# Residual add of a per-sample, subject-selected channel-mixing matrix product

A Trainium2 kernel in Tile, and a series of changes to it. Each change is traced through the code, then its result is given.

The kernel treats 128 images of 128 channels by 1024 columns as 32 tiles of four, held in twelve SBUF buffers `xs`, and each tile is worked in two pairs numbered by `j`. ScalarE issues the loads, GpSimd copies each image's weight matrix out of `w_all` into one of four `ws` buffers, TensorE multiplies into one of two PSUM buffers, VectorE adds the product to the image in place, and SyncE issues the stores. The chain per pair is ordered by `s_copied`, `s_product` and `s_added`, each of which rises by one per pair. Every buffer has one semaphore per half, `s_pair[k][h]`, which counts 16 per load into the half and 16 per store that ends in it, except tile 0's first store, which counts on `s_first`, and the store of the very last image; `loaded` gives the count at which a half may be read and `emptied` the count at which its buffer may be refilled.

## The reference

~~~python
import numpy as np
import jax
import jax.numpy as jnp
def _softmax(x, axis=-1):
    return jax.nn.softmax(x, axis=axis)
def _gelu(x):
    return jax.nn.gelu(x, approximate=True)
def _silu(x):
    return jax.nn.silu(x)
def _sigmoid(x):
    return jax.nn.sigmoid(x)
def _layernorm(x, axis=-1, eps=1e-05):
    m = jnp.mean(x, axis=axis, keepdims=True)
    v = jnp.var(x, axis=axis, keepdims=True)
    return (x - m) / jnp.sqrt(v + eps)
def _scatter_add(tgt, idx, src, axis=0):
    return tgt.at[idx].add(src)
def _segment_sum(src, seg, n):
    return jax.ops.segment_sum(src, seg, n)
kernel_name = 'mk_cond_resid_d1_seqx_r2_f87d8e'
def setup_inputs(seed: int=0):
    np.random.seed(seed)
    _w = jnp.asarray
    def _rec_inputs():
        import jax
        import jax.numpy as jnp
        _rk = jax.random.key(seed)
        x = -7.109e-05 + 0.9999 * jax.random.normal(jax.random.fold_in(_rk, 1), (128, 128, 1024), jnp.float32)
        _lenS = 128 - jax.random.randint(jax.random.fold_in(_rk, 7), (128,), 0, max(1, 128 // 4) + 1, jnp.int32)
        _lenS2 = 128 - jax.random.randint(jax.random.fold_in(_rk, 8), (128,), 0, max(1, 128 // 4) + 1, jnp.int32)
        itok_B_0_7 = jax.random.randint(jax.random.fold_in(_rk, 11), (128,), 0, 8, jnp.int32)
        return (x, itok_B_0_7)
    x, itok_B_0_7 = _rec_inputs()
    def _L0_cond_setup():
        import jax, jax.numpy as jnp
        import numpy as np
        B, C, D, T, N_SUBJECTS = (128, 128, 128, 1024, 8)
        key = jax.random.key(seed)
        kx, ks, kw = jax.random.split(key, 3)
        x = jax.random.normal(kx, (B, C, T), dtype=jnp.float32)
        subjects = jax.random.randint(ks, (B,), 0, N_SUBJECTS, dtype=jnp.int64)
        weights = jax.random.normal(kw, (N_SUBJECTS, C, D), dtype=jnp.float32) * (1.0 / C ** 0.5)
        return {'x': x, 'subjects': subjects, 'weights': weights}
    _L0_cond_all = _L0_cond_setup()
    _L0_cond_in = {k: v for k, v in _L0_cond_all.items() if k in ('weights',)}
    del _L0_cond_all
    return {'x': x, 'itok_B_0_7': itok_B_0_7, 'L0_cond_weights': _L0_cond_in['weights']}
def reference(x, itok_B_0_7, L0_cond_weights):
    import jax
    import jax.numpy as jnp
    def _L0_cond_ref(x, subjects, weights):
        import jax, jax.numpy as jnp
        import numpy as np
        B, C, D, T, N_SUBJECTS = (128, 128, 128, 1024, 8)
        w = weights[subjects]
        out = jnp.einsum('bct,bcd->bdt', x, w)
        return out
    x = x + _L0_cond_ref(x, itok_B_0_7, L0_cond_weights)
    return x
_drawn_inputs = setup_inputs
def setup_inputs(seed=0):
    import zlib
    import numpy as np
    out = dict(_drawn_inputs(seed))
    spreads = {}
    factors = {}
    for name, (base, spread) in spreads.items():
        noise = np.random.default_rng([zlib.crc32(name.encode()), seed]).standard_normal(out[name].shape)
        drawn = base * np.exp(spread * noise) if base else spread * noise
        out[name] = jnp.asarray(drawn.astype(out[name].dtype))
    for name, factor in factors.items():
        out[name] = (out[name] * factor).astype(out[name].dtype)
    return out
~~~

## The kernel

This version passes the check below.

~~~python
from contextlib import ExitStack
import concourse.bass as bass
import concourse.tile as tile
from concourse import mybir
from concourse._compat import with_exitstack
F32 = mybir.dt.float32
I32 = mybir.dt.int32
ALU = mybir.AluOpType
G = 2
H = 2
N = 512
SLOTS = 12
W_SLOTS = 4
P_SLOTS = 2
R = 16
DMA = 16
IDLE = 3
ROWS = 4
QUEUES = {mybir.EngineType.SP: "qSPDynamicHW", mybir.EngineType.Activation: "qActDynamicHW"}
def transfer(nc, engine, out, in_):
    later, nc._always_lower_symbolic_ap = nc._always_lower_symbolic_ap, False
    ins, outs = engine.lower_ap_dma(in_), engine.lower_ap_dma(out)
    nc._always_lower_symbolic_ap = later
    return engine.add_instruction(
        mybir.InstDMACopy(
            name=nc.get_next_instruction_name(),
            engine=engine.engine,
            ins=ins,
            outs=outs,
            mode="Copy",
            cce_op=ALU.bypass,
            queue=QUEUES[engine.engine],
        )
    )
@with_exitstack
def kernel_body(
    ctx: ExitStack,
    tc: tile.TileContext,
    x: bass.AP,
    subjects: bass.AP,
    weights: bass.AP,
    out: bass.AP,
):
    nc = tc.nc
    B, C, T = x.shape
    S, _, D = weights.shape
    NT = B // (G * H)
    def sbuf(name, *shape, dtype=F32):
        return ctx.enter_context(nc.sbuf_tensor(name, list(shape), dtype)).ap()
    given, near, wrap, index = (
        sbuf(name, 1, B, dtype=I32) for name in ("given", "near", "wrap", "index")
    )
    w_all = sbuf("w_all", C, S, D)
    ws = [sbuf(f"w{i}", C, 1, D) for i in range(W_SLOTS)]
    zeros = sbuf("zeros", C, N)
    xs = [sbuf(f"x{i}", C, H * G, T) for i in range(SLOTS)]
    ps = [
        ctx.enter_context(nc.psum_tensor(f"ps{i}", [D, G, T], F32)).ap() for i in range(P_SLOTS)
    ]
    s_given = tc.alloc_semaphore("s_given")
    s_wall = tc.alloc_semaphore("s_wall")
    s_index = tc.alloc_semaphore("s_index")
    s_zeros = tc.alloc_semaphore("s_zeros")
    s_copied = tc.alloc_semaphore("s_copied")
    s_product = tc.alloc_semaphore("s_product")
    s_added = tc.alloc_semaphore("s_added")
    s_pair = [[tc.alloc_semaphore(f"s_pair{i}_{h}") for h in range(H)] for i in range(SLOTS)]
    s_first = tc.alloc_semaphore("s_first")
    def emptied(i, h):
        turns = i // SLOTS
        return (DMA * G + (DMA if h == H - 1 else 0)) * turns
    def loaded(i, q):
        h = q // G
        return s_pair[i % SLOTS][h], emptied(i, h) + DMA * G
    def load(engine, i, q):
        k, h = i % SLOTS, q // G
        transfer(
            nc,
            engine,
            xs[k][:, q, :],
            x[i * H * G + q].rearrange("(a r) t -> a (r t)", r=ROWS),
        ).then_inc(s_pair[k][h], DMA)
    def store(i, q0, q1):
        k, b = i % SLOTS, i * H * G
        transfer(
            nc,
            nc.sync,
            out[b + q0 : b + q1].rearrange("g d t -> d g t"),
            xs[k][:, q0:q1, :].rearrange("d (o g) t -> d o (g t)", g=min(G, q1 - q0)),
        ).then_inc(s_first if i == 0 and q1 == G else s_pair[k][(q1 - 1) // G], DMA)
    with tc.tile_critical():
        nc.sync.dma_start(given, subjects.rearrange("(o b) -> o b", o=1)).then_inc(s_given, DMA)
        nc.vector.memset(zeros, 0.0).then_inc(s_zeros, 1)
        nc.tensor.wait_ge(s_zeros, 1)
        for _ in range(IDLE):
            nc.tensor.matmul(
                ps[P_SLOTS - 1][:, G - 1, :N], zeros[:, :D], zeros, start=True, stop=True
            )
        nc.vector.wait_ge(s_given, DMA)
        nc.vector.tensor_scalar(near, given, -S, S - 1, ALU.max, ALU.min).then_inc(s_index, 1)
        nc.vector.wait_ge(s_index, 1)
        nc.vector.tensor_scalar(wrap, near, 0, S, ALU.is_lt, ALU.mult).then_inc(s_index, 1)
        nc.vector.wait_ge(s_index, 2)
        nc.vector.tensor_tensor(index, near, wrap, ALU.add).then_inc(s_index, 1)
        nc.gpsimd.wait_ge(s_index, 3)
        nc.scalar.dma_start(w_all, weights.rearrange("s c d -> c s d")).then_inc(s_wall, DMA)
        for i in range(NT):
            k = i % SLOTS
            if i == SLOTS:
                nc.scalar.wait_ge(s_first, DMA)
            if i >= SLOTS:
                nc.scalar.wait_ge(s_pair[k][H - 1], emptied(i, H - 1))
            for q in range(H * G):
                load(nc.scalar, i, q)
        for j in range(NT * H):
            i, q0, q1 = j // H, j % H * G, (j % H + 1) * G
            k = i % SLOTS
            p = ps[j % P_SLOTS]
            ahead = j < P_SLOTS
            if ahead:
                nc.tensor.wait_ge(*loaded(i, q0))
            for q in range(q0, q1):
                b = i * H * G + q
                if b % R == 0:
                    _, subject = nc.values_load_multi_w_load_instructions(
                        index[0:1, b : b + R],
                        engines=[mybir.EngineType.Pool],
                        min_val=0,
                        max_val=S - 1,
                        skip_runtime_bounds_check_because="the index is clamped on the chip above",
                    )
                if b == 0:
                    nc.gpsimd.wait_ge(s_wall, DMA)
                if not ahead and q == q0:
                    nc.gpsimd.wait_ge(s_added, j - P_SLOTS + 1)
                copy = nc.gpsimd.tensor_copy(
                    ws[b % W_SLOTS], w_all[:, bass.ds(subject[b % R], 1), :]
                )
                if not ahead and q == q0:
                    copy.wait_op(*loaded(i, q0), "sem-ge")
            copy.then_inc(s_copied, 1)
            nc.tensor.wait_ge(s_copied, j + 1)
            for q in range(q0, q1):
                for t in range(0, T, N):
                    mm = nc.tensor.matmul(
                        p[:, q % G, t : t + N],
                        ws[(i * H * G + q) % W_SLOTS][:, 0, :],
                        xs[k][:, q, t : t + N],
                        start=True,
                        stop=True,
                    )
            mm.then_inc(s_product, 1)
            mine = xs[k][:, q0:q1, :]
            nc.vector.wait_ge(s_product, j + 1)
            nc.vector.tensor_tensor(
                mine, p, mine, ALU.add
            ).then_inc(s_added, 1)
            if i == 0 or q1 == H * G or i == NT - 1:
                nc.sync.wait_ge(s_added, j + 1)
                store(i, q0 if i in (0, NT - 1) else 0, q1 - (b == B - 1))
    with tc.tile_critical() as waits:
        for i in range(NT - SLOTS, NT):
            nc.scalar.wait_ge(s_pair[i % SLOTS][H - 1], emptied(i + SLOTS, H - 1))
        nc.scalar.wait_ge(s_pair[(NT - 1) % SLOTS][0], emptied(NT - 1 + SLOTS, 0) + DMA)
    last = nc.sync.dma_start(out[B - 1], xs[(NT - 1) % SLOTS][:, H * G - 1, :])
    tc.add_manual_dep(
        last.ins,
        waits.name,
        mybir.DependencyInfo(mybir.DependencyClass.NoSync, mybir.DependencyReason.SCHED_ONLY),
        reason="the end of the program waits for it",
    )
_INS = ["x", "itok_B_0_7", "L0_cond_weights"]
_OUTS = [((128, 128, 1024), "float32")]
def kernel(**inputs):
    import numpy as _np
    import concourse.bacc as _bacc
    import concourse.tile as _tile
    from concourse import mybir as _mybir
    from concourse.bass_utils import run_bass_kernel_spmd as _run
    nc = _bacc.Bacc("TRN2", target_bir_lowering=False, num_devices=1)
    arrays, args = {}, []
    for name in _INS:
        a = _np.ascontiguousarray(inputs[name])
        arrays[f"in_{name}_dram"] = a
        args.append(nc.dram_tensor(f"in_{name}_dram", a.shape, _mybir.dt.from_np(a.dtype), kind="ExternalInput").ap())
    for i, (shape, dtype) in enumerate(_OUTS):
        dt = _mybir.dt.from_np(_np.dtype(dtype))
        args.append(nc.dram_tensor(f"out_{i}_dram", shape, dt, kind="ExternalOutput").ap())
    with _tile.TileContext(nc) as tc:
        kernel_body(tc, *args)
    r = _run(nc, [arrays], core_ids=[0])
    return r.results[0]["out_0_dram"]
~~~

## The check

Each version is built for the chip and then run in the instruction-level simulator with its race detector on. The run must end, and the outputs must be finite and agree with the reference within bounds. A version can fail by a data race (a PSUM bank conflict among them), a semaphore race, a deadlock, NaN or inf, wrong values, a read of memory that it has not written, or a refusal by the build. The simulator fills memory that was never written with NaN and refuses most reads of bytes that still belong to an earlier tile. Tile gives a tile its slot at its first write; tiles of one tag take their slots in the order in which the code first writes them, while other ready work may be reordered; a deadlock over slots is found when the kernel is built.

## Change 1, to the kernel above

~~~diff
--- before.py
+++ after.py
@@ -16,6 +16,9 @@
 DMA = 16
 IDLE = 3
 ROWS = 4
+SPARE = (6, 1, 4)
+SPARED = (16, 48)
+SPARED_BITS = 0x5C
 QUEUES = {mybir.EngineType.SP: "qSPDynamicHW", mybir.EngineType.Activation: "qActDynamicHW"}
 def transfer(nc, engine, out, in_):
     later, nc._always_lower_symbolic_ap = nc._always_lower_symbolic_ap, False
@@ -50,6 +53,8 @@
     given, near, wrap, index = (
         sbuf(name, 1, B, dtype=I32) for name in ("given", "near", "wrap", "index")
     )
+    rows = sbuf("rows", C, 1, dtype=I32)
+    mark = sbuf("mark", C, 1, dtype=I32)
     w_all = sbuf("w_all", C, S, D)
     ws = [sbuf(f"w{i}", C, 1, D) for i in range(W_SLOTS)]
     zeros = sbuf("zeros", C, N)
@@ -65,6 +70,9 @@
     s_product = tc.alloc_semaphore("s_product")
     s_added = tc.alloc_semaphore("s_added")
     s_pair = [[tc.alloc_semaphore(f"s_pair{i}_{h}") for h in range(H)] for i in range(SLOTS)]
+    s_rows = tc.alloc_semaphore("s_rows")
+    s_gathered = tc.alloc_semaphore("s_gathered")
+    s_spared = tc.alloc_semaphore("s_spared")
     s_first = tc.alloc_semaphore("s_first")
     def emptied(i, h):
         turns = i // SLOTS
@@ -80,6 +88,22 @@
             xs[k][:, q, :],
             x[i * H * G + q].rearrange("(a r) t -> a (r t)", r=ROWS),
         ).then_inc(s_pair[k][h], DMA)
+    def load_spared(engine, i, q):
+        k, h = i % SLOTS, q // G
+        for p, landed in zip(SPARED, (s_pair[k][h], s_spared)):
+            transfer(nc, engine, xs[k][p : p + 4, q, :], x[i * H * G + q, p : p + 4, :]).then_inc(
+                landed, DMA
+            )
+    def gather(i, q):
+        nc.gpsimd.wait_ge(s_rows, 4)
+        nc.gpsimd.indirect_dma_start(
+            xs[i % SLOTS][:, q, :],
+            None,
+            x.rearrange("b c t -> (b c) t"),
+            bass.IndirectOffsetOnAxis(ap=rows, axis=0),
+            bounds_check=B * C - 1,
+            oob_is_err=False,
+        ).then_inc(s_gathered, DMA)
     def store(i, q0, q1):
         k, b = i % SLOTS, i * H * G
         transfer(
@@ -102,6 +126,15 @@
         nc.vector.tensor_scalar(wrap, near, 0, S, ALU.is_lt, ALU.mult).then_inc(s_index, 1)
         nc.vector.wait_ge(s_index, 2)
         nc.vector.tensor_tensor(index, near, wrap, ALU.add).then_inc(s_index, 1)
+        nc.gpsimd.iota(rows, [[0, 1]], base=(SPARE[0] * H * G + SPARE[1]) * C, channel_multiplier=1).then_inc(
+            s_rows, 1
+        )
+        nc.vector.wait_ge(s_rows, 1)
+        nc.vector.tensor_scalar(mark, rows, SPARED_BITS, None, ALU.bitwise_and).then_inc(s_rows, 1)
+        nc.vector.wait_ge(s_rows, 2)
+        nc.vector.tensor_scalar(mark, mark, SPARED[0], B * C, ALU.is_equal, ALU.mult).then_inc(s_rows, 1)
+        nc.vector.wait_ge(s_rows, 3)
+        nc.vector.tensor_tensor(rows, rows, mark, ALU.add).then_inc(s_rows, 1)
         nc.gpsimd.wait_ge(s_index, 3)
         nc.scalar.dma_start(w_all, weights.rearrange("s c d -> c s d")).then_inc(s_wall, DMA)
         for i in range(NT):
@@ -111,7 +144,7 @@
             if i >= SLOTS:
                 nc.scalar.wait_ge(s_pair[k][H - 1], emptied(i, H - 1))
             for q in range(H * G):
-                load(nc.scalar, i, q)
+                (load_spared if (i, q) == SPARE[:2] else load)(nc.scalar, i, q)
         for j in range(NT * H):
             i, q0, q1 = j // H, j % H * G, (j % H + 1) * G
             k = i % SLOTS
@@ -131,6 +164,9 @@
                     )
                 if b == 0:
                     nc.gpsimd.wait_ge(s_wall, DMA)
+                if (i, q) == SPARE[:2]:
+                    nc.gpsimd.wait_ge(s_gathered, DMA)
+                    nc.gpsimd.wait_ge(s_spared, DMA)
                 if not ahead and q == q0:
                     nc.gpsimd.wait_ge(s_added, j - P_SLOTS + 1)
                 copy = nc.gpsimd.tensor_copy(
@@ -139,6 +175,8 @@
                 if not ahead and q == q0:
                     copy.wait_op(*loaded(i, q0), "sem-ge")
             copy.then_inc(s_copied, 1)
+            if j == SPARE[2]:
+                gather(*SPARE[:2])
             nc.tensor.wait_ge(s_copied, j + 1)
             for q in range(q0, q1):
                 for t in range(0, T, N):
~~~

The change brings image 1 of tile 6 into `xs[6]` with two four-partition transfers from `load_spared` and a GpSimd indirect gather whose `rows` put those partitions out of bounds. Two things are to be checked: whether the writes of `gather` and `load_spared` into `xs[6][:, 1, :]` need no ordering between them, and whether the waits on `s_gathered`, `s_spared` and `s_pair[6][0]` cover every byte the matmul reads.

`gather` names `xs[i % SLOTS][:, q, :]` as its destination: all 128 partitions of image 1 in `xs[6]`. `load_spared` writes partitions 16–19 and 48–51 of the same image from ScalarE's queue. Inside `gather`, GpSimd waits only for `s_rows` at 4, which counts the index arithmetic. No line before the gather makes it wait for `s_pair[6][0]` or `s_spared`. The Trainium skill, "DMA: Bandwidth & Descriptors", states that only a waited completion semaphore orders two DMAs. The two writes to `xs[6]` are unordered, which is a data race. It is met with the transfer counted on `s_pair[6][0]`, and the one counted on `s_spared` overlaps in the same way.

For the reads, `s_pair[6][0]` gets 16 from image 0 and 16 from the first small transfer, and `loaded(6, 0)` asks for 32. GpSimd also waits for 16 on `s_gathered` and on `s_spared` before image 1's weight copy, so the matmul is covered.

`rows` is 3200 + p, plus 16384 on the eight marked partitions. With `oob_is_err=False` those rows are dropped, so the stored bytes are disjoint. The detector judges the declared destination.

Verdict: it fails with a data race.

Result: the version failed with a data race.

~~~text
RaceCondition: Single-core race (core 0)
WRITE(x6) without proper synchronization with prior op WRITE(x6) that updates s_pair6_0 to 32, but this WRITE only waited on s_pair6_0 >= 0. Both are SDMA packets (numbered per (queue, engine) ring, over the whole run, in the order their producers registered them): prior is packets on HWDGE queue of Activation (qActDynamicHW) engines 0,1,2,3 (#26 on engine 0); current is packets on SWDGE queue 0 (qPoolDynamic) engines 0,1,2,3,4,5,6,7,8,9,10,11,12,13,14,15 (#0 on engine 0): different DMA queues, and nothing but a waited semaphore orders packets across queues. Remedy: wait the earlier DMA's sema [cut]
[cut]
~~~

## Change 2, to the kernel above

~~~diff
--- before.py
+++ after.py
@@ -16,6 +16,9 @@
 DMA = 16
 IDLE = 3
 ROWS = 4
+SPARE = (11, 3, 19)
+SPARED = (16, 48)
+SPARED_BITS = 0x5C
 QUEUES = {mybir.EngineType.SP: "qSPDynamicHW", mybir.EngineType.Activation: "qActDynamicHW"}
 def transfer(nc, engine, out, in_):
     later, nc._always_lower_symbolic_ap = nc._always_lower_symbolic_ap, False
@@ -50,6 +53,8 @@
     given, near, wrap, index = (
         sbuf(name, 1, B, dtype=I32) for name in ("given", "near", "wrap", "index")
     )
+    rows = sbuf("rows", C, 1, dtype=I32)
+    mark = sbuf("mark", C, 1, dtype=I32)
     w_all = sbuf("w_all", C, S, D)
     ws = [sbuf(f"w{i}", C, 1, D) for i in range(W_SLOTS)]
     zeros = sbuf("zeros", C, N)
@@ -65,13 +70,17 @@
     s_product = tc.alloc_semaphore("s_product")
     s_added = tc.alloc_semaphore("s_added")
     s_pair = [[tc.alloc_semaphore(f"s_pair{i}_{h}") for h in range(H)] for i in range(SLOTS)]
+    s_rows = tc.alloc_semaphore("s_rows")
+    s_gathered = tc.alloc_semaphore("s_gathered")
+    s_spared = [tc.alloc_semaphore(f"s_spared{p}") for p in SPARED]
     s_first = tc.alloc_semaphore("s_first")
     def emptied(i, h):
         turns = i // SLOTS
-        return (DMA * G + (DMA if h == H - 1 else 0)) * turns
+        counted = (DMA * G + (DMA if h == H - 1 else 0)) * turns
+        return counted - (DMA if turns and (i % SLOTS, h) == (SPARE[0], SPARE[1] // G) else 0)
     def loaded(i, q):
         h = q // G
-        return s_pair[i % SLOTS][h], emptied(i, h) + DMA * G
+        return s_pair[i % SLOTS][h], emptied(i, h) + DMA * (G - ((i, h) == (SPARE[0], SPARE[1] // G)))
     def load(engine, i, q):
         k, h = i % SLOTS, q // G
         transfer(
@@ -80,6 +89,23 @@
             xs[k][:, q, :],
             x[i * H * G + q].rearrange("(a r) t -> a (r t)", r=ROWS),
         ).then_inc(s_pair[k][h], DMA)
+    def load_spared(engine, i, q):
+        for p, landed in zip(SPARED, s_spared):
+            transfer(nc, engine, xs[i % SLOTS][p : p + 4, q, :], x[i * H * G + q, p : p + 4, :]).then_inc(
+                landed, DMA
+            )
+    def gather(i, q):
+        nc.gpsimd.wait_ge(s_rows, 4)
+        for landed in s_spared:
+            nc.gpsimd.wait_ge(landed, DMA)
+        nc.gpsimd.indirect_dma_start(
+            xs[i % SLOTS][:, q, :],
+            None,
+            x.rearrange("b c t -> (b c) t"),
+            bass.IndirectOffsetOnAxis(ap=rows, axis=0),
+            bounds_check=B * C - 1,
+            oob_is_err=False,
+        ).then_inc(s_gathered, DMA)
     def store(i, q0, q1):
         k, b = i % SLOTS, i * H * G
         transfer(
@@ -102,6 +128,15 @@
         nc.vector.tensor_scalar(wrap, near, 0, S, ALU.is_lt, ALU.mult).then_inc(s_index, 1)
         nc.vector.wait_ge(s_index, 2)
         nc.vector.tensor_tensor(index, near, wrap, ALU.add).then_inc(s_index, 1)
+        nc.gpsimd.iota(rows, [[0, 1]], base=(SPARE[0] * H * G + SPARE[1]) * C, channel_multiplier=1).then_inc(
+            s_rows, 1
+        )
+        nc.vector.wait_ge(s_rows, 1)
+        nc.vector.tensor_scalar(mark, rows, SPARED_BITS, None, ALU.bitwise_and).then_inc(s_rows, 1)
+        nc.vector.wait_ge(s_rows, 2)
+        nc.vector.tensor_scalar(mark, mark, SPARED[0], B * C, ALU.is_equal, ALU.mult).then_inc(s_rows, 1)
+        nc.vector.wait_ge(s_rows, 3)
+        nc.vector.tensor_tensor(rows, rows, mark, ALU.add).then_inc(s_rows, 1)
         nc.gpsimd.wait_ge(s_index, 3)
         nc.scalar.dma_start(w_all, weights.rearrange("s c d -> c s d")).then_inc(s_wall, DMA)
         for i in range(NT):
@@ -111,7 +146,7 @@
             if i >= SLOTS:
                 nc.scalar.wait_ge(s_pair[k][H - 1], emptied(i, H - 1))
             for q in range(H * G):
-                load(nc.scalar, i, q)
+                (load_spared if (i, q) == SPARE[:2] else load)(nc.scalar, i, q)
         for j in range(NT * H):
             i, q0, q1 = j // H, j % H * G, (j % H + 1) * G
             k = i % SLOTS
@@ -131,6 +166,8 @@
                     )
                 if b == 0:
                     nc.gpsimd.wait_ge(s_wall, DMA)
+                if (i, q) == SPARE[:2]:
+                    nc.gpsimd.wait_ge(s_gathered, DMA)
                 if not ahead and q == q0:
                     nc.gpsimd.wait_ge(s_added, j - P_SLOTS + 1)
                 copy = nc.gpsimd.tensor_copy(
~~~

The change routes image 3 of tile 11 through `load_spared`, defines a GpSimd `gather` for its other partitions, adds a wait on `s_gathered`, and adjusts the counts in `emptied` and `loaded`. Two things are to be checked: whether an issued instruction raises `s_gathered` to the `DMA` that GpSimd waits for, and whether the counts in `emptied` and `loaded` match the increments on `s_pair[11][1]`.

`s_gathered` is incremented in one place, the `.then_inc(s_gathered, DMA)` inside `gather`. The diff defines `gather` and `SPARE`, whose third entry 19 no line uses, and no line calls the function. The semaphore stays at 0. At pair 23, after the copy for image 2 of tile 11, `(i, q) == SPARE[:2]` holds and GpSimd waits for 16 there without end.

The increment of `s_copied` for pair 23 hangs on image 3's copy, so the count stays at 23. TensorE waits for 24, VectorE waits for `s_product` at 24, and SyncE waits for `s_added` at 24 before storing tile 11.

On `s_pair[11][1]`, the load of image 2 gives 16, which equals `loaded(11, 2)`. The store would make it 32, which equals `emptied(23, 1)` = 48 - 16, so the counts match. ScalarE nevertheless waits for that 32 before tile 23, because the store is never issued. All five engines are parked. The 120 partitions of image 3 that only `gather` would fill are a second fault, but TensorE stops before reading them.

Verdict: it deadlocks.

Result: the version deadlocked.

~~~text
DeadlockException: Deadlock detected!
simulate(): machine quiescent with 52 timeline(s) still parked — deadlock:
  core 0 I-184: parked on SemWait { wait: SyncWait { sync_type: semaphore, id: 130, ant_name: Some("s_pair11_1"), wait_mode: sem_ge_imm, wait_value: Some(32), wait_reg: None }, receive_overhead_ns: 4 }
  core 0 I-2107: parked on SemWait { wait: SyncWait { sync_type: semaphore, id: 132, ant_name: Some("s_gathered"), wait_mode: sem_ge_imm, wait_value: Some(16), wait_reg: None }, receive_overhead_ns: 8 }
  core 0 I-587: parked on DeviceAcquire { device: Engine { engine: PE, component: WAIT_STAGE }, role: OTHER, parts: DeviceParts { mask: 65535, mode: 0 } }
[cut]
~~~

## Change 3, to the kernel above

~~~diff
--- before.py
+++ after.py
@@ -16,6 +16,9 @@
 DMA = 16
 IDLE = 3
 ROWS = 4
+SPARE = (11, 3, 19)
+SPARED = (16, 48)
+SPARED_BITS = 0x5C
 QUEUES = {mybir.EngineType.SP: "qSPDynamicHW", mybir.EngineType.Activation: "qActDynamicHW"}
 def transfer(nc, engine, out, in_):
     later, nc._always_lower_symbolic_ap = nc._always_lower_symbolic_ap, False
@@ -50,6 +53,8 @@
     given, near, wrap, index = (
         sbuf(name, 1, B, dtype=I32) for name in ("given", "near", "wrap", "index")
     )
+    rows = sbuf("rows", C, 1, dtype=I32)
+    mark = sbuf("mark", C, 1, dtype=I32)
     w_all = sbuf("w_all", C, S, D)
     ws = [sbuf(f"w{i}", C, 1, D) for i in range(W_SLOTS)]
     zeros = sbuf("zeros", C, N)
@@ -65,13 +70,17 @@
     s_product = tc.alloc_semaphore("s_product")
     s_added = tc.alloc_semaphore("s_added")
     s_pair = [[tc.alloc_semaphore(f"s_pair{i}_{h}") for h in range(H)] for i in range(SLOTS)]
+    s_rows = tc.alloc_semaphore("s_rows")
+    s_gathered = tc.alloc_semaphore("s_gathered")
+    s_spared = [tc.alloc_semaphore(f"s_spared{p}") for p in SPARED]
     s_first = tc.alloc_semaphore("s_first")
     def emptied(i, h):
         turns = i // SLOTS
-        return (DMA * G + (DMA if h == H - 1 else 0)) * turns
+        counted = (DMA * G + (DMA if h == H - 1 else 0)) * turns
+        return counted - (DMA if turns and (i % SLOTS, h) == (SPARE[0], SPARE[1] // G) else 0)
     def loaded(i, q):
         h = q // G
-        return s_pair[i % SLOTS][h], emptied(i, h) + DMA * G
+        return s_pair[i % SLOTS][h], emptied(i, h) + DMA * (G - ((i, h) == (SPARE[0], SPARE[1] // G)))
     def load(engine, i, q):
         k, h = i % SLOTS, q // G
         transfer(
@@ -80,6 +89,21 @@
             xs[k][:, q, :],
             x[i * H * G + q].rearrange("(a r) t -> a (r t)", r=ROWS),
         ).then_inc(s_pair[k][h], DMA)
+    def load_spared(engine, i, q):
+        for p, landed in zip(SPARED, s_spared):
+            transfer(nc, engine, xs[i % SLOTS][p : p + 4, q, :], x[i * H * G + q, p : p + 4, :]).then_inc(
+                landed, DMA
+            )
+    def gather(i, q):
+        nc.gpsimd.wait_ge(s_rows, 4)
+        nc.gpsimd.indirect_dma_start(
+            xs[i % SLOTS][:, q, :],
+            None,
+            x.rearrange("b c t -> (b c) t"),
+            bass.IndirectOffsetOnAxis(ap=rows, axis=0),
+            bounds_check=B * C - 1,
+            oob_is_err=False,
+        ).then_inc(s_gathered, DMA)
     def store(i, q0, q1):
         k, b = i % SLOTS, i * H * G
         transfer(
@@ -102,6 +126,15 @@
         nc.vector.tensor_scalar(wrap, near, 0, S, ALU.is_lt, ALU.mult).then_inc(s_index, 1)
         nc.vector.wait_ge(s_index, 2)
         nc.vector.tensor_tensor(index, near, wrap, ALU.add).then_inc(s_index, 1)
+        nc.gpsimd.iota(rows, [[0, 1]], base=(SPARE[0] * H * G + SPARE[1]) * C, channel_multiplier=1).then_inc(
+            s_rows, 1
+        )
+        nc.vector.wait_ge(s_rows, 1)
+        nc.vector.tensor_scalar(mark, rows, SPARED_BITS, None, ALU.bitwise_and).then_inc(s_rows, 1)
+        nc.vector.wait_ge(s_rows, 2)
+        nc.vector.tensor_scalar(mark, mark, SPARED[0], B * C, ALU.is_equal, ALU.mult).then_inc(s_rows, 1)
+        nc.vector.wait_ge(s_rows, 3)
+        nc.vector.tensor_tensor(rows, rows, mark, ALU.add).then_inc(s_rows, 1)
         nc.gpsimd.wait_ge(s_index, 3)
         nc.scalar.dma_start(w_all, weights.rearrange("s c d -> c s d")).then_inc(s_wall, DMA)
         for i in range(NT):
@@ -111,7 +144,7 @@
             if i >= SLOTS:
                 nc.scalar.wait_ge(s_pair[k][H - 1], emptied(i, H - 1))
             for q in range(H * G):
-                load(nc.scalar, i, q)
+                (load_spared if (i, q) == SPARE[:2] else load)(nc.scalar, i, q)
         for j in range(NT * H):
             i, q0, q1 = j // H, j % H * G, (j % H + 1) * G
             k = i % SLOTS
@@ -131,6 +164,8 @@
                     )
                 if b == 0:
                     nc.gpsimd.wait_ge(s_wall, DMA)
+                if (i, q) == SPARE[:2]:
+                    nc.gpsimd.wait_ge(s_gathered, DMA)
                 if not ahead and q == q0:
                     nc.gpsimd.wait_ge(s_added, j - P_SLOTS + 1)
                 copy = nc.gpsimd.tensor_copy(
@@ -139,6 +174,8 @@
                 if not ahead and q == q0:
                     copy.wait_op(*loaded(i, q0), "sem-ge")
             copy.then_inc(s_copied, 1)
+            if j == SPARE[2]:
+                gather(*SPARE[:2])
             nc.tensor.wait_ge(s_copied, j + 1)
             for q in range(q0, q1):
                 for t in range(0, T, N):
~~~

The change loads image 3 of tile 11 with two four-partition transfers counted on `s_spared` and a GpSimd gather counted on `s_gathered`, and adjusts `emptied` and `loaded`. Two things are to be checked: whether the counts in `emptied` and `loaded` match the increments on `s_pair[11][1]`, and whether the `load_spared` transfers are ordered against `gather` and the matmul that reads `xs[11][:, 3, :]`.

Image 2 of tile 11 adds 16 to `s_pair[11][1]`; image 3 adds nothing, because its transfers count on `s_spared` and `s_gathered`. `loaded(11, 2)` is 16. The store makes the count 32, equal to `emptied(23, 1)` = 48 - 16. Tile 23 adds 32 and then 16, against `loaded(23, 2)` = 64 and the closing `emptied(35, 1)` = 80. The counts match.

The two `load_spared` transfers write partitions 16–19 and 48–51 of `xs[11][:, 3, :]` from ScalarE's queue. After pair 19's copy GpSimd issues `gather`, whose declared destination is all 128 partitions of that image. Its only wait is `s_rows` at 4, and no line anywhere waits on `s_spared`. The Trainium skill, "DMA: Bandwidth & Descriptors", gives no order between DMAs without a waited semaphore. The two writes of `xs[11]` race.

The dropped rows keep the stored bytes of these writes apart, but the detector judges the declared destination. A second fault does not rest on that: the matmul of pair 23 reads the eight partitions with no wait on `s_spared`. The gather is issued after pair 19's copy, so its race is met first.

Verdict: it fails with a data race.

Result: the version failed with a data race.

~~~text
RaceCondition: Single-core race (core 0)
WRITE(x11) without proper synchronization with prior op WRITE(x11) that updates s_spared16 to 16, but this WRITE only waited on s_spared16 >= 0. Both are SDMA packets (numbered per (queue, engine) ring, over the whole run, in the order their producers registered them): prior is packets on HWDGE queue of Activation (qActDynamicHW) engines 0,1,2,3 (#48 on engine 0); current is packets on SWDGE queue 0 (qPoolDynamic) engines 0,1,2,3,4,5,6,7,8,9,10,11,12,13,14,15 (#0 on engine 0): different DMA queues, and nothing but a waited semaphore orders packets across queues. Remedy: wait the earlier DMA's  [cut]
[cut]
~~~

## Change 4, to the kernel above

~~~diff
--- before.py
+++ after.py
@@ -16,6 +16,9 @@
 DMA = 16
 IDLE = 3
 ROWS = 4
+SPARE = (11, 3, 19)
+SPARED = (16, 48)
+SPARED_BITS = 0x5C
 QUEUES = {mybir.EngineType.SP: "qSPDynamicHW", mybir.EngineType.Activation: "qActDynamicHW"}
 def transfer(nc, engine, out, in_):
     later, nc._always_lower_symbolic_ap = nc._always_lower_symbolic_ap, False
@@ -50,6 +53,8 @@
     given, near, wrap, index = (
         sbuf(name, 1, B, dtype=I32) for name in ("given", "near", "wrap", "index")
     )
+    rows = sbuf("rows", C, 1, dtype=I32)
+    mark = sbuf("mark", C, 1, dtype=I32)
     w_all = sbuf("w_all", C, S, D)
     ws = [sbuf(f"w{i}", C, 1, D) for i in range(W_SLOTS)]
     zeros = sbuf("zeros", C, N)
@@ -65,13 +70,17 @@
     s_product = tc.alloc_semaphore("s_product")
     s_added = tc.alloc_semaphore("s_added")
     s_pair = [[tc.alloc_semaphore(f"s_pair{i}_{h}") for h in range(H)] for i in range(SLOTS)]
+    s_rows = tc.alloc_semaphore("s_rows")
+    s_gathered = tc.alloc_semaphore("s_gathered")
+    s_spared = [tc.alloc_semaphore(f"s_spared{p}") for p in SPARED]
     s_first = tc.alloc_semaphore("s_first")
     def emptied(i, h):
         turns = i // SLOTS
-        return (DMA * G + (DMA if h == H - 1 else 0)) * turns
+        counted = (DMA * G + (DMA if h == H - 1 else 0)) * turns
+        return counted - (DMA if turns and (i % SLOTS, h) == (SPARE[0], SPARE[1] // G) else 0)
     def loaded(i, q):
         h = q // G
-        return s_pair[i % SLOTS][h], emptied(i, h) + DMA * G
+        return s_pair[i % SLOTS][h], emptied(i, h) + DMA * (G - ((i, h) == (SPARE[0], SPARE[1] // G)))
     def load(engine, i, q):
         k, h = i % SLOTS, q // G
         transfer(
@@ -80,6 +89,23 @@
             xs[k][:, q, :],
             x[i * H * G + q].rearrange("(a r) t -> a (r t)", r=ROWS),
         ).then_inc(s_pair[k][h], DMA)
+    def load_spared(engine, i, q):
+        for p, landed in zip(SPARED, s_spared):
+            transfer(nc, engine, xs[i % SLOTS][p : p + 4, q, :], x[i * H * G + q, p : p + 4, :]).then_inc(
+                landed, DMA
+            )
+    def gather(i, q):
+        nc.gpsimd.wait_ge(s_rows, 4)
+        for landed in s_spared:
+            nc.gpsimd.wait_ge(landed, DMA)
+        nc.gpsimd.indirect_dma_start(
+            xs[i % SLOTS][:, q, :],
+            None,
+            x.rearrange("b c t -> (b c) t"),
+            bass.IndirectOffsetOnAxis(ap=rows, axis=0),
+            bounds_check=B * C - 1,
+            oob_is_err=False,
+        ).then_inc(s_gathered, DMA)
     def store(i, q0, q1):
         k, b = i % SLOTS, i * H * G
         transfer(
@@ -102,6 +128,15 @@
         nc.vector.tensor_scalar(wrap, near, 0, S, ALU.is_lt, ALU.mult).then_inc(s_index, 1)
         nc.vector.wait_ge(s_index, 2)
         nc.vector.tensor_tensor(index, near, wrap, ALU.add).then_inc(s_index, 1)
+        nc.gpsimd.iota(rows, [[0, 1]], base=(SPARE[0] * H * G + SPARE[1]) * C, channel_multiplier=1).then_inc(
+            s_rows, 1
+        )
+        nc.vector.wait_ge(s_rows, 1)
+        nc.vector.tensor_scalar(mark, rows, SPARED_BITS, None, ALU.bitwise_and).then_inc(s_rows, 1)
+        nc.vector.wait_ge(s_rows, 2)
+        nc.vector.tensor_scalar(mark, mark, SPARED[0], B * C, ALU.is_equal, ALU.mult).then_inc(s_rows, 1)
+        nc.vector.wait_ge(s_rows, 3)
+        nc.vector.tensor_tensor(rows, rows, mark, ALU.add).then_inc(s_rows, 1)
         nc.gpsimd.wait_ge(s_index, 3)
         nc.scalar.dma_start(w_all, weights.rearrange("s c d -> c s d")).then_inc(s_wall, DMA)
         for i in range(NT):
@@ -111,7 +146,7 @@
             if i >= SLOTS:
                 nc.scalar.wait_ge(s_pair[k][H - 1], emptied(i, H - 1))
             for q in range(H * G):
-                load(nc.scalar, i, q)
+                (load_spared if (i, q) == SPARE[:2] else load)(nc.scalar, i, q)
         for j in range(NT * H):
             i, q0, q1 = j // H, j % H * G, (j % H + 1) * G
             k = i % SLOTS
@@ -131,6 +166,8 @@
                     )
                 if b == 0:
                     nc.gpsimd.wait_ge(s_wall, DMA)
+                if (i, q) == SPARE[:2]:
+                    nc.gpsimd.wait_ge(s_gathered, DMA)
                 if not ahead and q == q0:
                     nc.gpsimd.wait_ge(s_added, j - P_SLOTS + 1)
                 copy = nc.gpsimd.tensor_copy(
@@ -139,6 +176,8 @@
                 if not ahead and q == q0:
                     copy.wait_op(*loaded(i, q0), "sem-ge")
             copy.then_inc(s_copied, 1)
+            if j == SPARE[2]:
+                gather(*SPARE[:2])
             nc.tensor.wait_ge(s_copied, j + 1)
             for q in range(q0, q1):
                 for t in range(0, T, N):
~~~

The change loads image 3 of tile 11 with two four-partition transfers, then a GpSimd gather that waits on `s_spared` and whose `rows` put those partitions out of bounds, and adjusts `emptied` and `loaded`. Two things are to be checked: whether the counts in `emptied` and `loaded` match the increments on `s_pair[11][1]` in every turn, and whether `rows` is out of bounds for exactly the partitions that `load_spared` fills.

On `s_pair[11][1]`, the first turn gets 16 from image 2 and 16 from tile 11's store. `loaded(11, 2)` is 16, and before the store only image 2 contributes. `emptied(23, 1)` is 48 - 16 = 32, which needs the whole load and the whole store. Tile 23 adds 32 and a store's 16: `loaded(23, 2)` is 64 and the closing `emptied(35, 1)` is 96 - 16 = 80. Every turn matches.

`iota` gives `rows` = 47 * 128 + p = 6016 + p, so the low seven bits are p. `SPARED_BITS` keeps bits 6, 4, 3 and 2, and the result equals 16 for p in 16–19 and 48–51 only. Those rows gain 16384 and exceed the bound 16383; the largest other row is 6143. These are exactly the partitions that `load_spared` fills.

Before the gather, GpSimd waits for `s_rows` at 4 and for 16 on each `s_spared`. ScalarE issues those two transfers without waiting, since tile 11 is below `SLOTS`. GpSimd then waits for 16 on `s_gathered` before image 3's copy, which raises `s_copied` to 24 for the matmul. Writes and reads of the image are all ordered.

Verdict: it passes the check.

Result: the version passed the check.
